# A change to a kernel

A Trainium2 kernel in raw Bass. Each change is traced through the code before it is run; then its result is given, and at the end why.

## The inputs

From the reference program:

~~~python
kernel_name = 'mk_macaron_d1_jaxref_r8_068b1b'
_drawn_inputs = setup_inputs
def setup_inputs(seed: int=0):
    np.random.seed(seed)
    _w = jnp.asarray
    def _L0_attn_setup():
        import jax, jax.numpy as jnp
        import numpy as np
        HEADS = 16
        PHI = (1.0 + np.sqrt(5.0)) / 2.0
        def phi_bias(L):
            pos = jnp.arange(L, dtype=jnp.float32) * PHI % 1.0
            dist = jnp.abs(pos[:, None] - pos[None, :])
            return jnp.log(jnp.exp(-dist) + 1e-08)
        key = jax.random.key(seed)
        k1, k2, k3, k4 = jax.random.split(key, 4)
        B, L, D = (2, 256, 128)
        x = jax.random.normal(k1, (B, L, D), dtype=jnp.float32)
        w_qkv = jax.random.normal(k2, (D, 3 * D), dtype=jnp.float32) * D ** (-0.5)
        w_proj = jax.random.normal(k3, (D, D), dtype=jnp.float32) * D ** (-0.5)
        b_proj = jax.random.normal(k4, (D,), dtype=jnp.float32) * 0.01
        return {'x': x, 'w_qkv': w_qkv, 'w_proj': w_proj, 'b_proj': b_proj}
    _L0_attn_in = _L0_attn_setup()
    def _L0_ffn_setup():
        import jax, jax.numpy as jnp
        import numpy as np
        DIM = 128
        HIDDEN = 512
        E = 8
        B, S = (2, 512)
        key = jax.random.key(seed)
        ks = jax.random.split(key, 8)
        sd = 1.0 / np.sqrt(DIM)
        sh = 1.0 / np.sqrt(HIDDEN)
        return {'x': jax.random.normal(ks[0], (B, S, DIM), dtype=jnp.float32), 'router_w': jax.random.uniform(ks[1], (DIM, E), jnp.float32, -sd, sd), 'router_b': jax.random.uniform(ks[2], (E,), jnp.float32, -sd, sd), 'w1': jax.random.uniform(ks[3], (E, DIM, 2 * HIDDEN), jnp.float32, -sd, sd), 'b1': jax.random.uniform(ks[4], (E, 2 * HIDDEN), jnp.float32, -sd, sd), 'w2': jax.random.uniform(ks[5], (E, HIDDEN, DIM), jnp.float32, -sh, sh), 'b2': jax.random.uniform(ks[6], (E, DIM), jnp.float32, -sh, sh)}
    _L0_ffn_in = _L0_ffn_setup()
    _d = {'L0_attn_x': _L0_attn_in['x'], 'L0_attn_w_qkv': _L0_attn_in['w_qkv'], 'L0_attn_w_proj': _L0_attn_in['w_proj'], 'L0_attn_b_proj': _L0_attn_in['b_proj'], 'L0_ffn_router_w': _L0_ffn_in['router_w'], 'L0_ffn_router_b': _L0_ffn_in['router_b'], 'L0_ffn_w1': _L0_ffn_in['w1'], 'L0_ffn_b1': _L0_ffn_in['b1'], 'L0_ffn_w2': _L0_ffn_in['w2'], 'L0_ffn_b2': _L0_ffn_in['b2']}
    _x0 = _d['L0_attn_x']
    _d['L0_attn_x'] = jax.random.normal(jax.random.fold_in(jax.random.key(seed), 1), (4, 1024, 128), dtype=_x0.dtype)
    del _x0
    return _d
def setup_inputs(seed=0):
    import zlib
    import numpy as np
    out = dict(_drawn_inputs(seed))
    spreads = {}
    factors = {'L0_attn_b_proj': 3.85, 'L0_ffn_b1': 3.219}
    for name, (base, spread) in spreads.items():
        noise = np.random.default_rng([zlib.crc32(name.encode()), seed]).standard_normal(out[name].shape)
        drawn = base * np.exp(spread * noise) if base else spread * noise
        out[name] = jnp.asarray(drawn.astype(out[name].dtype))
    for name, factor in factors.items():
        out[name] = (out[name] * factor).astype(out[name].dtype)
    return out
~~~

## The kernel

This version passes the check below. Parts that the changes do not touch are left out, as marked.

~~~python
from contextlib import ExitStack
import concourse.bass as bass
from concourse import mybir
P = 128
D = 128
B, L = 4, 1024
NTOK = B * L
NT = NTOK // P
HEADS, DH = 16, 8
NHEAD = B * HEADS
E, HID = 8, 512
ET = NT + E - 1
REGION = NTOK + P
SPARE = E - 1
ROW = 2 * D + 1
W1 = 2 * HID + 2 * HID // P
KT = L // P
HALF = 512
# ... lines 19 to 24 left out
SLOTS = 5
PARTS = "mhl", "hml"
STORES = 4
SROWS = 4 * DH
DIMSTEP = HEADS * 2 * L
# ... lines 30 to 36 stand in the diff
ALU = mybir.AluOpType
ACT = mybir.ActivationFunctionType
AX = mybir.AxisListType
F32 = mybir.dt.float32
BF16 = mybir.dt.bfloat16
I32 = mybir.dt.int32
# ... lines 43 to 50 left out
    def sb(self, name, shape, dt=F32):
        return self.ctx.enter_context(self.nc.sbuf_tensor(name, shape, dt))
# ... lines 53 to 56 left out
def scatter_group(nc, pool, d, g, n):
    row = ROW
    for t in range(4 * n, 4 * n + 4):
        pool.indirect_dma_start(
            out=d.sorted[g.turn], out_offset=bass.IndirectOffsetOnAxis(ap=g.pos[:, t:t + 1], axis=0),
            in_=g.rows[:, t * row:(t + 1) * row], in_offset=None).then_inc(g.s_put, 16)
class Plan:
    def __init__(self, m, tag, counts):
        self.cnt, self.pad, self.end, self.step, self.top, self.gap = (
            m.sb(f"{n}_{tag}", [P, E]) for n in ("cnt", "pad", "end", "step", "top", "gap"))
        self.whole = m.sb(f"whole_{tag}", [P, E], I32)
        self.before, self.below = m.sb(f"before_{tag}", [P, ET, E]), m.sb(f"below_{tag}", [P, ET, E])
        self.eidf, self.rows, self.limit = (m.sb(f"{n}_{tag}", [P, ET]) for n in ("eidf", "rows", "limit"))
        self.s_cnt = m.sem(f"s_cnt_{tag}")
        self.counts = counts
def fill_regions(sp, d, turn, done):
    to = bass.AP(tensor=d.sorted[turn].tensor, offset=0, ap=[[ROW, P], [REGION * ROW, E], [1, ROW]])
    rows = bass.AP(tensor=d.padding.tensor, offset=0, ap=[[ROW, P], [P * ROW, E], [1, ROW]])
    sp.dma_start(to, rows).then_inc(done, 16)
def fill_spare(sp, d, turn, done):
    sp.dma_start(d.sorted[turn][E * REGION:, :], d.padding[E * P:, :]).then_inc(done, 16)
def plan_tiles(nc, dve, g, p):
# ... lines 79 to 81 left out
    dve.drain()
    nc.vector.tensor_scalar(p.pad[:], p.cnt[:], float(P - 1), None, ALU.add)
    nc.vector.tensor_scalar(p.top[:], p.cnt[:], -float(P), 0.0, ALU.add, ALU.max)
    dve.drain()
# ... lines 86 to 88 left out
    dve.drain()
# ... lines 90 to 92 left out
    dve.drain()
    nc.vector.tensor_copy(p.pad[:], p.whole[:])
    dve.drain()
    nc.vector.tensor_tensor_scan(p.end[:], g.const[:, C_ONE:C_ONE + E], p.pad[:], 0.0, ALU.mult, ALU.add)
    nc.vector.tensor_scalar(p.step[:], p.pad[:], -1.0, float(REGION), ALU.mult, ALU.add)
    dve.drain()
    nc.vector.tensor_tensor(p.before[:], p.end[:].unsqueeze(1).to_broadcast([P, ET, E]),
                            tile_row.unsqueeze(2).to_broadcast([P, ET, E]), ALU.is_le)
    dve.drain()
    nc.vector.tensor_reduce(p.eidf[:], p.before[:], AX.X, ALU.add)
    nc.vector.tensor_tensor(p.below[:], p.before[:], p.gap[:].unsqueeze(1).to_broadcast([P, ET, E]), ALU.mult)
    dve.drain()
# ... lines 105 to 108 left out
    dve.drain()
    nc.vector.tensor_reduce(p.rows[:], p.before[:], AX.X, ALU.add)
    nc.vector.tensor_scalar(p.limit[:], p.limit[:], p.top[:, 0:1], None, ALU.add)
    dve.drain()
    nc.vector.tensor_tensor(p.rows[:], p.rows[:], tile_row, ALU.add)
    dve.drain()
    nc.vector.tensor_tensor(g.trow[:], p.rows[0:1, :], p.limit[0:1, :], ALU.min)
    nc.vector.tensor_tensor(g.twice[:], p.rows[:], p.limit[:], ALU.subtract)
    dve.drain()
    nc.vector.tensor_scalar(g.twice[:], g.twice[:], g.const[:, C_PART:C_PART + 1], float(NTOK), ALU.is_gt,
                            ALU.mult)
def phase_first(nc, d, g):
    groups = NT // 4
    with ExitStack() as ctx:
# ... lines 123 to 125 left out
        def sb(name, shape, dt=F32):
            return m.sb(f"{name}_first", shape, dt)
        def banks(name):
            return [m.ps(f"{name}{s}_first", [P, HALF]) for s in range(2)]
        stats, mv = sb("stats", [P, 2, 4, 6]), sb("mv", [P, 2, 4, 2])
        var, std, rstd = (sb(n, [P, 2, 4]) for n in ("var", "std", "rstd"))
        xT = sb("xT", [P, 2, HALF])
        psT = banks("psT")
        s_var, s_std, s_xn, s_tp, s_xT, s_used = (
            sem(n) for n in ("var", "std", "xn", "tp", "xT", "used"))
        xn, xt = g.xn, g.xt
        s_src = [sem(f"src{n}") for n in range(groups)]
        psL = banks("psL")
        logit, eq, row = (sb(n, [P, 2, 4, E]) for n in ("logit", "eq", "row"))
        hot, upto = sb("hot", [P, 2, E, 5]), sb("upto", [P, 2, E, 5])
        best, pick, posf = (sb(n, [P, 2, 4]) for n in ("best", "pick", "posf"))
        s_upto, s_rank, s_read, s_pos = sem("upto"), sem("rank"), sem("read"), sem("pos")
# ... lines 143 to 170 left out
        def _(pool):
            pool.wait_ge(g.s_filled["a"], 16)
            for t in range(groups):
                pool.wait_ge(s_pos, t + 1)
# ... lines 175 to 178 left out
        def _(dve):
            def normalise(n):
                s = n % 2
                for j in range(4):
                    last = nc.vector.tensor_scalar(
                        xn[:, 4 * n + j, 0:D], xt[:, 4 * n + j, :],
                        mv[:, s, j, 0:1], rstd[:, s, j:j + 1], ALU.subtract, ALU.mult)
                last.then_inc(s_xn, 1)
            iota = g.const[:, C_IOTA:C_IOTA + E].unsqueeze(1).to_broadcast([P, 4, E])
            for t in range(-2, groups + 1):
                turned, fresh = t + 1, t + 2
                choose = live(t)
                place = live(t - 1)
# ... lines 192 to 197 left out
                if choose:
                    dve.wait_ge(s_used, t + 1)
# ... lines 200 to 202 left out
                if place:
                    dve.wait_ge(s_rank, t)
                    nc.vector.tensor_tensor(row[:, o], hot[:, o, :, 1:5].rearrange("p e j -> p j e"),
                                            psL[o][:, 4 * E:8 * E].rearrange("p (j e) -> p j e", e=E),
                                            ALU.mult).then_inc(s_read, 1)
                dve.drain()
# ... lines 209 to 212 left out
                dve.drain()
                if place:
                    nc.vector.tensor_copy(g.pos[:, 4 * t - 4:4 * t], posf[:, o]).then_inc(s_pos, 1)
# ... lines 216 to 218 left out
                if live(fresh):
                    dve.wait_ge(s_src[fresh], 16)
                    for j in range(4):
                        nc.vector.bn_stats(stats[:, s, j, :], xt[:, 4 * fresh + j, :])
                dve.drain()
# ... lines 224 to 228 left out
                dve.drain()
                if live(fresh):
                    nc.vector.tensor_scalar(var[:, s, :], mv[:, s, :, 1], LN_EPS, None, ALU.add)\
                        .then_inc(s_var, 1)
                if choose:
                    nc.vector.tensor_reduce(pick[:, s], eq[:, s], AX.X, ALU.min)
                    dve.drain()
# ... lines 236 to 239 left out
                    dve.drain()
# ... lines 241 to 244 left out
                if live(fresh):
                    dve.wait_ge(s_std, fresh + 1)
                    nc.vector.reciprocal(rstd[:, s, :], std[:, s, :])
                    dve.drain()
            plan_tiles(nc, dve, g, plan)
        @block.tensor
        def _(pe):
            pe.wait_ge(s_small, 3 * 16)
            def turn(n):
                s = n % 2
                pe.wait_ge(s_xn, n + 1)
                if n >= 2:
                    pe.wait_ge(s_xT, n - 1)
                for j in range(4):
                    last = nc.tensor.transpose(psT[s][:, j * D:(j + 1) * D], xn[:, 4 * n + j, 0:D], g.ident)
                last.then_inc(s_tp, 1)
            def use(n):
                s = n % 2
                pe.wait_ge(s_xT, n + 1)
                if n >= 2:
                    pe.wait_ge(s_read, n - 1)
                for j in range(4):
                    last = nc.tensor.matmul(psL[s][:, j * E:(j + 1) * E], xT[:, s, j * D:(j + 1) * D],
                                            g.wr[:], start=True, stop=True)
                last.then_inc(s_used, 1)
            def rank(n):
                s, at = n % 2, 4 * E
                pe.wait_ge(s_upto, n + 1)
                out = psL[s][:, at:at + 4 * E].rearrange("p (j e) -> p j e", e=E)
                nc.tensor.matmul(out, g.const[:, C_TRI:C_TRI + P],
                                 hot[:, s, :, 1:5].rearrange("p e j -> p j e"), start=True, stop=False)
                nc.tensor.matmul(out, g.const[:, C_ONE:C_ONE + P],
                                 upto[:, s, :, 0:4].rearrange("p e j -> p j e"), start=False,
                                 stop=True).then_inc(s_rank, 1)
                if n == groups - 1:
                    nc.tensor.matmul(psL[1 - s][:, 0:E], g.const[:, C_ONE:C_ONE + P], upto[:, s, :, 4],
                                     start=True, stop=True).then_inc(plan.s_cnt, 1)
# ... lines 282 to 288 left out
        def _(act):
            for t in range(-2, groups + 1):
                n, s = t + 1, (t + 1) % 2
                if live(n):
                    act.wait_ge(s_tp, n + 1)
                    if n >= 2:
                        act.wait_ge(s_used, n - 1)
                    nc.scalar.copy(xT[:, s, :], psT[s][:]).then_inc(s_xT, 1)
                n, s = t + 2, t % 2
                if live(n):
                    act.wait_ge(s_var, n + 1)
                    nc.scalar.activation(std[:, s, :], var[:, s, :], ACT.Sqrt).then_inc(s_std, 1)
def phase_attend(nc, d, g):
    groups = NT // 4
    with ExitStack() as ctx:
# ... lines 304 to 306 left out
        stats, mv = m.sb("stats_attend", [P, 2, 4, 6]), m.sb("mv_attend", [P, 2, 4, 2])
        var, std, rstd = (m.sb(f"{n}_attend", [P, 2, 4]) for n in ("var", "std", "rstd"))
        xn, xT = m.sb("xn_attend", [P, 2, HALF]), m.sb("xT_attend", [P, 2, HALF])
# ... lines 310 to 312 left out
        psT, psV = banks("psT"), banks("psV")
        psQ = [banks(f"psQ{z}") for z in range(2)]
        s_src = [m.sem(f"s_src{n}_attend") for n in range(groups)]
        s_var, s_std, s_xn, s_tp, s_xT = (m.sem(f"s_{n}_attend") for n in ("var", "std", "xn", "tp", "xT"))
# ... lines 317 to 354 left out
        def _(dve):
            nc.vector.tensor_scalar(minus[:], g.ident, -1.0, None, ALU.mult).then_inc(s_prep, 1)
            nc.vector.tensor_scalar(g.wqkv[:, 0:D], g.wqkv[:, 0:D], float(DH) ** -0.5, None, ALU.mult)\
                .then_inc(s_prep, 1)
            for t in range(-2, groups):
                n, s = t + 1, (t + 1) % 2
                if live(n):
                    if n >= 2:
                        dve.wait_ge(s_tp, n - 1)
# ... lines 364 to 369 left out
                if live(n):
# ... lines 371 to 373 left out
                    dve.drain()
                    for j in range(4):
                        nc.vector.bn_aggr(mv[:, s, j, :], stats[:, s, j, :])
                    dve.drain()
                    nc.vector.tensor_scalar(var[:, s, :], mv[:, s, :, 1], LN_EPS, None, ALU.add)\
                        .then_inc(s_var, 1)
# ... lines 380 to 387 left out
                if live(n):
                    dve.wait_ge(s_std, n + 1)
                    nc.vector.reciprocal(rstd[:, s, :], std[:, s, :])
                    dve.drain()
        @block.tensor
        def _(pe):
            pe.wait_ge(s_prep, 2)
            def project(n, z):
                s = n % 2
                if z == 0:
                    pe.wait_ge(s_xT, n + 1)
                if n >= 2:
                    pe.wait_ge(s_lo, 2 * n - 3 + z)
                nc.tensor.matmul(psQ[z][s][:], g.wqkv[:, z * D:(z + 1) * D], xT[:, s, :],
                                 start=True, stop=True).then_inc(s_qk, 1)
            for t in range(-2, groups):
# ... lines 404 to 427 left out
                if live(n):
                    pe.wait_ge(s_xn, n + 1)
                    if n >= 2:
                        pe.wait_ge(s_xT, n - 1)
# ... lines 432 to 434 left out
                    last.then_inc(s_tp, 1)
        @block.scalar
        def _(act):
            for t in range(-2, groups):
                n, s = t + 1, (t + 1) % 2
                if live(n):
                    act.wait_ge(s_tp, n + 1)
                    if n >= 2:
                        act.wait_ge(s_vp, n - 1)
                    nc.scalar.copy(xT[:, s, :], psT[s][:]).then_inc(s_xT, 1)
# ... lines 445 to 449 left out
                if live(n):
                    act.wait_ge(s_var, n + 1)
                    nc.scalar.activation(std[:, s, :], var[:, s, :], ACT.Sqrt).then_inc(s_std, 1)
# ... lines 453 to 461 left out
def phase_experts(nc, d, g, tag):
    to = d.results[tag]
    with ExitStack() as ctx:
# ... lines 465 to 478 left out
        S = {n: m.sem(f"s_{n}{tag}") for n in
             ("xt", "xsT", "w1s", "h", "sig", "hid", "id", "yp", "y", "go")}
# ... lines 481 to 486 left out
        def steps(eng, step):
            for i in range(1 - XBUF, XBUF):
                step(i, i, i, 0)
            with eng.Fori(0, LOOPS) as q:
                for r in range(XBUF, 2 * XBUF):
                    step(q * XBUF + r, r, None, q)
            for i in range(AFTER, T + 1):
                step(i, i, i, 0)
# ... lines 495 to 499 left out
        def _(sp):
            def step(i, r, at, q):
                if live(at, -3):
                    if later(at, -3, XBUF):
                        sp.wait_ge(S["xt"], i)
                        sp.wait_ge(S["id"], i)
                    n = (r + 3) % XBUF
                    row = sp.value_load(g.trow[0:1, bass.ds(i + 3, 1)], min_val=0,
                                        max_val=E * REGION + (SPARE - 1) * P)
                    sp.dma_start(xs[:, n, :], d.sorted[tag][bass.ds(row, P), :]).then_inc(s_xs[n], 16)
            steps(sp, step)
        @block.gpsimd
        def _(pool):
            def step(i, r, at, q):
                if live(at, 1):
                    s = (r + 1) % 2
                    pool.wait_ge(S["y"], i)
                    pool.sem_inc(S["go"], 1)
                    pool.indirect_dma_start(
                        out=to, in_=y[:, s, :], in_offset=None,
                        bounds_check=NTOK - 1, oob_is_err=False,
                        out_offset=bass.IndirectOffsetOnAxis(
                            ap=ids[:, (r + 3) % XBUF:(r + 3) % XBUF + 1], axis=0)).then_inc(s_st[s], 16)
# ... lines 523 to 526 left out
        def _(pe):
            pe.wait_ge(g.s_w, 48)
            def step(i, r, at, q):
# ... lines 530 to 541 left out
                if live(at, -1):
# ... lines 543 to 545 left out
                    nc.tensor.transpose(psX[:, 0:P], xs[:, (r + 1) % XBUF, 0:D], g.ident)\
                        .then_inc(S["xt"], 1)
# ... lines 548 to 559 left out
        def _(dve):
            dve.wait_ge(g.s_w, 48)
            nc.vector.tensor_scalar(g.b2, g.b2, 0.5, None, ALU.mult)
            dve.drain()
            def expert(i):
                return dve.value_load(g.eid[0:1, bass.ds(i, 1)], min_val=0, max_val=E - 1)
            def step(i, r, at, q):
# ... lines 567 to 582 left out
                if live(at, 1):
                    more = xb[:, (r + 3) % XBUF, :]
                    dve.drain()
# ... lines 586 to 606 left out
        def _(act):
            nc.scalar.activation(warm[:], g.const[0:1, 0:1], ACT.Sigmoid)
            def step(i, r, at, q):
                s = r % 2
                if live(at, 0):
                    act.wait_ge(S["h"], 2 * i + 1)
                    if later(at, 0, 2):
                        act.wait_ge(S["hid"], i - 1)
                    for c in range(4):
                        b = 2 * HID + 4 + c
                        last = nc.scalar.activation(sig[:, s, c * P:(c + 1) * P],
                                                    psG[s][:, c * P:(c + 1) * P], ACT.Sigmoid,
                                                    bias=w1s[:, s, b:b + 1])
                    last.then_inc(S["sig"], 1)
                if live(at, -1):
                    act.wait_ge(S["xt"], i + 2)
                    if later(at, -1, 2):
                        act.wait_ge(S["h"], 2 * i)
                    nc.scalar.copy(xsT[:, 1 - s, :], psX[:, 0:P]).then_inc(S["xsT"], 1)
# ... lines 626 to 630 left out
def load_num(sp, d, g, b):
    sums = d.sums.rearrange("(b h) e t -> b h e t", h=HEADS)
    sp.dma_start(g.num[:, b % 2, :], sums[b, :, 0:DH, :]).then_inc(g.s_num_in[b], 16)
# ... lines 634 to 637 left out
def load_rec(sp, d, g, b):
    sp.wait_ge(g.s_rec_out[b], 16)
    each = bass.AP(tensor=d.rec.tensor, offset=b * (HEADS * L), ap=[[L, HEADS], [0, DH], [1, L]])
    sp.dma_start(g.each[:, b % 2, :], each).then_inc(g.s_each[b], 16)
def store_parts(sp, d, g, n, z):
    for slot, parts in (((0, "mhl"), (3, "h")), ((0, "hml"), (3, "hm")))[z]:
        first = g.part[:, n, z, PARTS[z].index(parts), :]
        src = bass.AP(tensor=first.tensor, offset=first.offset,
                      ap=[list(first.ap[0]), [HALF, len(parts)], [1, HALF]])
        to = bass.AP(tensor=d.qk.tensor,
                     offset=n // 2 * BATCHSTEP + slot * SLOTSTEP + z * L + n % 2 * HALF,
                     ap=[[2 * L, P], [SLOTSTEP, len(parts)], [1, HALF]])
        sp.dma_start(to, src).then_inc(g.s_out[n % 2], 16)
def load_max_parts(sp, d, g, head, batch, b):
    at = head * (2 * L) + batch * (BATCHSTEP - DIMSTEP)
    for u in range(4):
        q, k = u // 2 * HALF, L + u % 2 * HALF
        src = bass.AP(tensor=d.qk.tensor, offset=at + q, ap=[[DIMSTEP, SROWS], [k - q, 2], [1, HALF]])
        sp.dma_start(g.maxop[b][32 * u:32 * u + SROWS, :, :], src).then_inc(g.s_mop[b], 16)
def load_parts(sp, d, g, head, batch, b):
    at = head * (2 * L) + batch * (BATCHSTEP - DIMSTEP)
# ... lines 659 to 662 left out
def phase_attention_last(nc, d, g):
    with ExitStack() as ctx:
# ... lines 665 to 673 left out
        osum = [m.sb(f"osum{s}", [P, HALF]) for s in range(2)]
        psS = [m.ps(f"psS{s}", [P, 2, HALF]) for s in range(2)]
        psE = [m.ps(f"psE{s}", [P, HALF]) for s in range(3)]
        psV = m.ps("psV", [P, HALF])
# ... lines 678 to 681 left out
        s_t, s_exp = m.sem("s_t"), m.sem("s_exp")
        s_diag, s_vst = m.sem("s_diag"), m.sem("s_vst")
        s_pv, s_ev = m.sem("s_pv"), m.sem("s_ev")
        s_os = g.s_os
# ... lines 686 to 695 stand in the diff
        pickhead = g.const[:, C_DIAG:C_DIAG + KT * P]
        psO, psT = psS[0][:, 0, :], psS[0][:, 1, :]
        psD = psE[0:2]
        s_aT_last = m.sem("s_aT_late")
        s_pick, s_spread = m.sem("s_pick"), m.sem("s_spread")
        warm = m.sb("warm_last", [1, 1])
        psL = [psS[1][:, n, :] for n in range(2)]
        s_aT, s_o, s_x, s_var, s_std, s_rs, s_xn, s_tp, s_xT = (
            m.sem(f"s_{n}_last") for n in ("aT", "o", "x", "var", "std", "rs", "xn", "tp", "xT"))
        s_used, s_upto, s_rank, s_read, s_pos = (
            m.sem(f"s_{n}_last") for n in ("used", "upto", "rank", "read", "pos"))
        plan = Plan(m, "last", psL[groups % 2])
        block = ctx.enter_context(nc.Block(no_gpsimd_drain=True))
        N = NHEAD
# ... lines 710 to 713 left out
        def steps(eng, step, lo, hi):
            for i in range(lo, NBUF):
                step(i, i, i, 0)
            with eng.Fori(0, N // NBUF - 2) as q:
                for k in range(NBUF, 2 * NBUF):
                    step(q * NBUF + k, k, None, q)
            for i in range(N - NBUF, hi):
                step(i, i, i, 0)
        def live(at, head):
            return at is None or 0 <= at + head < N
        def later(at, head, n):
            return at is None or at + head >= n
        def filled(q, r, head):
            return q + (r + head) // NBUF + 1
        def is_group(n):
            return 0 <= n < groups
# ... lines 730 to 732 left out
        def _(sp):
            def step(i, r, at, q):
# ... lines 735 to 785 left out
            sp.wait_ge(s_diag, 2 * N)
            sp.dma_start(pickhead, d.pickhead).then_inc(s_pick, 16)
            for s in range(2):
                sp.wait_ge(s_os[s], 16 * (N // 2))
# ... lines 790 to 796 left out
        def _(pe):
            pe.wait_ge(s_init, 16 * 2 * NBUF)
            def step(i, r, at, q):
                def weigh(kt):
                    b = r % NBUF
                    for half in range(2):
                        n = 2 * kt + half
                        turn = 16 * b + n
# ... lines 805 to 807 left out
                        if later(at, 0, 1) or n >= BANK_AGE[turn]:
                            pe.wait_ge(s_exp, 16 * i + n + 1 - BANK_AGE[turn])
# ... lines 810 to 847 left out
                for p in range(4):
# ... lines 849 to 853 left out
                    if live(at, 0):
                        weigh(2 * p + 1)
                    if live(at, -1):
                        gather(p)
# ... lines 858 to 867 stand in the diff
                    pe.wait_ge(s_x, n)
                for j in range(4):
                    last = nc.tensor.matmul(psO[:, j * D:(j + 1) * D], aT[:, n % 2, j * D:(j + 1) * D],
                                            g.wproj[:], start=True, stop=True)
                last.then_inc(s_o, 1)
            def turn(n):
                pe.wait_ge(s_xn, n + 1)
                if n >= 1:
                    pe.wait_ge(s_xT, n)
                for j in range(4):
                    last = nc.tensor.transpose(psT[:, j * D:(j + 1) * D], xn[:, 4 * n + j, 0:D], g.ident)
                last.then_inc(s_tp, 1)
            def use(n):
                s = n % 2
                pe.wait_ge(s_xT, n + 1)
                if n >= 2:
                    pe.wait_ge(s_read, n - 1)
                for j in range(4):
                    last = nc.tensor.matmul(psL[s][:, j * E:(j + 1) * E], xT[:, s, j * D:(j + 1) * D],
                                            g.wr[:], start=True, stop=True)
                last.then_inc(s_used, 1)
            def rank(n):
                s, at = n % 2, 4 * E
                pe.wait_ge(s_upto, n + 1)
                out = psL[s][:, at:at + 4 * E].rearrange("p (j e) -> p j e", e=E)
                nc.tensor.matmul(out, g.const[:, C_TRI:C_TRI + P],
                                 hot[:, s, :, 1:5].rearrange("p e j -> p j e"), start=True, stop=False)
                nc.tensor.matmul(out, g.const[:, C_ONE:C_ONE + P],
                                 upto[:, s, :, 0:4].rearrange("p e j -> p j e"), start=False,
                                 stop=True).then_inc(s_rank, 1)
                if n == groups - 1:
# ... lines 899 to 916 stand in the diff
                    pe.wait_ge(g.s_rec, B)
                    pe.wait_ge(s_pick, 16)
                    pe.wait_ge(s_exp, 16 * N)
                for j in range(4):
                    k = 4 * s + j
                    last = nc.tensor.matmul(psD[s][:, j * P:(j + 1) * P], pickhead[:, k * P:(k + 1) * P],
# ... lines 923 to 939 stand in the diff
            for s in range(2):
                nc.vector.memset(vst[s][:, :, DH:VW], 1.0).then_inc(s_one, 1)
            for s in range(2):
                nc.vector.memset(mpart[s][:, 2:4, :], 0.0).then_inc(s_one, 1)
            def step(i, r, at, q):
                for n in range(KT):
                    if at == N - 4 and n in (3, 5):
                        reciprocals(n // 2 - 1)
                    if at == N - 3 and n == 5:
                        reciprocals(2)
                    if n == 2 and live(at, 1):
                        dve.wait_ge(s_mp, i + 2)
                        if later(at, 1, 2):
                            dve.wait_ge(s_mr[(r + 3) % NBUF], 64 * filled(q, r, -1))
                        nc.vector.transpose(mrow[(r + 1) % 2][:],
                                            mpart[(r + 1) % 2][:].rearrange("p a t -> p (a t)"))\
                            .then_inc(s_mt, 1)
                    if live(at, 2):
                        qt = ORDER[n]
                        dve.wait_ge(s_s, 8 * (i + 2) + n + 1)
                        if n == 0 and later(at, 2, 2):
                            dve.wait_ge(s_mp, i + 1)
                        nc.vector.tensor_reduce(nmax[r % 2][:, qt:qt + 1], psS[n % 2][:], AX.XY, ALU.max,
                                                negate=True).then_inc(s_max, 1)
            def reciprocals(b):
                dve.wait_ge(g.s_den_in[b], 16)
                if b >= 2:
# ... lines 967 to 1076 stand in the diff
            def step(i, r, at, q):
                for n in range(16):
                    if live(at, 0):
                        act.wait_ge(s_t, 16 * i + n + 1)
                        if n == 0 and later(at, 0, 2):
# ... lines 1082 to 1086 left out
                        lo = kt * PBLK + half * HALF
                        nc.scalar.activation(prob[r % 2][:, lo:lo + HALF], psE[BANK[16 * (r % NBUF) + n]][:],
# ... lines 1089 to 1095 left out
                    if at is not None and n % 4 == 3:
                        between(at, n // 4)
            def turned(n):
                s = n % 2
                act.wait_ge(s_tp, n + 1)
                if n >= 2:
# ... lines 1102 to 1114 stand in the diff
                                                bias=less[:, s, j:j + 1], scale=rstd[:, s, j:j + 1])
# ... lines 1116 to 1123 stand in the diff
        def _(pool):
            pool.wait_ge(s_one, 5)
            nc.gpsimd.memset(none[:], 0.0)
            pool.drain()
            diag = g.const[:, C_DIAG:C_DIAG + KT * P].rearrange("p (k q) -> p k q", q=P)
            def step(i, r, at, q):
                if live(at, 1):
# ... lines 1131 to 1136 left out
                    nc.gpsimd.tensor_tensor(mp[:, 0, :], nm[:], none[:], ALU.add)
                    pool.drain()
                    nc.gpsimd.tensor_tensor(mp[:, 1, :], nm[:], mp[:, 0, :], ALU.subtract).then_inc(s_mp, 1)
                if live(at, 0):
                    if not live(at, 1):
                        pool.wait_ge(s_pv, i - 1)
# ... lines 1143 to 1148 stand in the diff
                        nc.gpsimd.tensor_tensor(dst, dst, diag[:, 4 * h:4 * h + 4, :],
                                                ALU.mult).then_inc(s_diag, 1)
                        if at is not None:
                            ahead(at, h)
# ... lines 1153 to 1163 stand in the diff
                return bass.AP(tensor=full.tensor, offset=full.offset + 4 * h * (PBLK + P),
                               ap=[list(full.ap[0]), [PBLK + P, 4], [1, P]])
            def divide(n):
                b, c = n // 2, slice(n % 2 * HALF, (n % 2 + 1) * HALF)
                if n % 2 == 0:
                    pool.wait_ge(g.s_num_in[b], 16)
                    pool.wait_ge(g.s_each[b], 16)
                if n >= 2:
                    pool.wait_ge(s_o, n - 1)
# ... lines 1173 to 1179 stand in the diff
                pool.wait_ge(s_pos, t + 1)
                scatter_group(nc, pool, d, g, t)
            pool.wait_ge(g.s_put, 16 * NT)
class Names:
    pass
def build(nc, ins, out):
# ... lines 1186 to 1188 left out
    d.sorted = {turn: nc.dram_tensor(f"sorted_{turn}", (E * REGION + SPARE * P, ROW), F32,
                                     kind="Internal").ap() for turn in "ab"}
# ... lines 1191 to 1193 left out
    d.rec = nc.dram_tensor("reciprocals", (B, HEADS, L), F32, kind="Internal").ap()
    d.qk = nc.dram_tensor("qk_parts", (B, SLOTS, DH, HEADS, 2, L), BF16, kind="Internal").ap()
    with ExitStack() as ctx:
        m = Mem(nc, ctx)
        g.rows = m.sb("rows", [P, NT * ROW])
        g.xn = g.rows[:].rearrange("p (t r) -> p t r", r=ROW)
        g.xt = g.xn[:, :, D + 1:]
# ... lines 1201 to 1208 left out
        g.s_filled = {turn: m.sem(f"s_filled_{turn}") for turn in "ab"}
        g.s_spare = {turn: m.sem(f"s_spare_{turn}") for turn in "ab"}
        g.pos = m.sb("pos", [P, NT], I32)
        g.eid = m.sb("eid", [1, ET], I32)
        g.trow = m.sb("trow", [1, ET], I32)
        g.twice = m.sb("twice", [P, ET])
        def experts(tag):
            g.s_w, g.s_put = m.sem(f"s_w{tag}"), m.sem(f"s_put{tag}")
            g.turn = tag
# ... lines 1218 to 1225 left out
        with ExitStack() as actx:
            am = Mem(nc, actx)
            g.num, g.den = am.sb("num", [P, 2, L]), am.sb("den", [P, 2, P])
            g.each, g.rec = am.sb("each", [P, 2, L]), am.sb("rec", [P, 2, P])
            g.s_num_in, g.s_den_in, g.s_rec_out, g.s_each = (
                [am.sem(f"s_{n}{b}") for b in range(B)] for n in ("num_in", "den_in", "rec_out", "each"))
# ... lines 1232 to 1247 left out
def kernel(L0_attn_x, L0_attn_w_qkv, L0_attn_w_proj, L0_attn_b_proj, L0_ffn_router_w, L0_ffn_router_b,
# ... lines 1249 to 1255 left out
    pos = (np.arange(L, dtype=np.float32) * phi) % np.float32(1.0)
# ... lines 1257 to 1324 left out
~~~

## The check

Each version is built for the chip and then run in the instruction-level simulator with its race detector on. The run must end, and the outputs must be finite and agree with the reference within bounds. A version can fail by a data race, a semaphore race, a deadlock, NaN or inf, wrong values, a read of memory that it has not written, or a refusal by the build. The simulator fills memory that was never written with NaN and refuses most reads of bytes that still belong to an earlier tile.

## Change 1, to the kernel above

~~~diff
--- before.py
+++ after.py
@@ -30,7 +30,7 @@
 SLOTSTEP = DH * DIMSTEP
 BATCHSTEP = SLOTS * SLOTSTEP
 PBLK = L
-LEAD = 2
+LEAD = 3
 XBUF = 4
 NBUF = 4
 LN_EPS = 1e-5
@@ -686,10 +686,10 @@
         groups = NT // 4
         xn, xt = g.xn, g.xt
         aT, xT = m.sb("aT", [P, 2, HALF]), m.sb("xT_last", [P, 2, HALF])
-        stats, mv = m.sb("stats_last", [P, 2, 4, 6]), m.sb("mv_last", [P, 2, 4, 2])
-        var, std, rstd, less = (m.sb(f"{n}_last", [P, 2, 4]) for n in ("var", "std", "rstd", "less"))
-        half_var, root = m.sb("half_var", [P, 4]), m.sb("root", [P, 4])
-        bits = m.sb("bits", [P, 4], I32)
+        stats, mv = m.sb("stats_last", [P, 4, 4, 6]), m.sb("mv_last", [P, 4, 4, 2])
+        var, std, rstd, less = (m.sb(f"{n}_last", [P, 4, 4]) for n in ("var", "std", "rstd", "less"))
+        half_var, root = m.sb("half_var", [P, LEAD, 4]), m.sb("root", [P, LEAD, 4])
+        bits = m.sb("bits", [P, LEAD, 4], I32)
         logit, eq, row = (m.sb(f"{n}_last", [P, 2, 4, E]) for n in ("logit", "eq", "row"))
         hot, upto = m.sb("hot_last", [P, 2, E, 5]), m.sb("upto_last", [P, 2, E, 5])
         best, pick, posf = (m.sb(f"{n}_last", [P, 2, 4]) for n in ("best", "pick", "posf"))
@@ -858,10 +858,10 @@
                     if at is not None:
                         between(at, p)
             def project(n):
-                if n < groups - 2:
+                if n < groups - 3:
                     pe.wait_ge(s_aT, n + 1)
                 else:
-                    pe.wait_ge(s_aT_last, n - (groups - 2) + 1)
+                    pe.wait_ge(s_aT_last, n - (groups - 3) + 1)
                 if n == 0:
                     pe.wait_ge(s_max, 8 * N)
                 if n >= 1:
@@ -899,18 +899,28 @@
                     nc.tensor.matmul(psL[1 - s][:, 0:E], g.const[:, C_ONE:C_ONE + P], upto[:, s, :, 4],
                                      start=True, stop=True).then_inc(plan.s_cnt, 1)
             def between(at, p):
+                if (at, p) == (N - 3, 3):
+                    project(0)
                 if (at, p) == (N - 2, 0):
-                    project(0)
-                if (at, p) == (N - 2, 2):
                     project(1)
+                if (at, p) == (N - 2, 1):
+                    project(2)
                 if (at, p) == (N - 1, 0):
                     turn(0)
                 if (at, p) == (N - 1, 1):
-                    project(2)
+                    use(0)
+                    turn(1)
                 if (at, p) == (N - 1, 2):
-                    use(0)
+                    rank(0)
                 if (at, p) == (N - 1, 3):
-                    turn(1)
+                    use(1)
+                if (at, p) == (N, 0):
+                    turn(2)
+                if (at, p) == (N, 1):
+                    rank(1)
+                    project(3)
+                if (at, p) == (N, 2):
+                    use(2)
             def spread(n):
                 s = n % 2
                 if n == groups - 2:
@@ -923,17 +933,28 @@
                                             g.rec[:, (B - 1) % 2, :], start=True, stop=True)
                 last.then_inc(s_spread, 1)
             steps(pe, step, -2, N + 1)
-            for t in range(0, groups):
-                if is_group(t + 1) and t + 1 >= LEAD:
-                    turn(t + 1)
-                if t == 3:
-                    spread(groups - 2)
-                    spread(groups - 1)
-                if is_group(t + 3):
-                    project(t + 3)
-                if is_group(t + 1):
-                    use(t + 1)
-                rank(t)
+            rank(2)
+            project(4)
+            turn(3)
+            use(3)
+            project(5)
+            rank(3)
+            turn(4)
+            use(4)
+            spread(6)
+            spread(7)
+            rank(4)
+            turn(5)
+            use(5)
+            project(6)
+            rank(5)
+            project(7)
+            turn(6)
+            use(6)
+            turn(7)
+            rank(6)
+            use(7)
+            rank(7)
         @block.vector
         def _(dve):
             nc.vector.memset(psV[:], 0.0).then_inc(s_one, 1)
@@ -967,110 +988,154 @@
                     dve.wait_ge(g.s_rec_out[b - 2], 16)
                 nc.vector.reciprocal(g.rec[:, b % 2, :], g.den[:, b % 2, :]).then_inc(g.s_rec, 1)
             def divide_last(n):
-                if n % 2 == 0:
-                    dve.wait_ge(g.s_num_in[B - 1], 16)
+                b, c = n // 2, slice(n % 2 * HALF, (n % 2 + 1) * HALF)
+                dve.wait_ge(g.s_num_in[b], 16)
                 dve.wait_ge(s_o, n - 1)
-                dve.wait_ge(s_spread, n % 2 + 1)
-                nc.vector.tensor_tensor(aT[:, n % 2, :], g.num[:, (B - 1) % 2, n % 2 * HALF:(n % 2 + 1) * HALF],
-                                        psD[n % 2][:], ALU.mult).then_inc(s_aT_last, 1)
+                if b < B - 1:
+                    dve.wait_ge(g.s_each[b], 16)
+                    each = g.each[:, b % 2, c]
+                else:
+                    dve.wait_ge(s_spread, n % 2 + 1)
+                    each = psD[n % 2][:]
+                nc.vector.tensor_tensor(aT[:, n % 2, :], g.num[:, b % 2, c], each, ALU.mult)\
+                    .then_inc(s_aT_last, 1)
             def new_x(n):
                 dve.wait_ge(s_o, n + 1)
                 nc.vector.tensor_tensor(
                     xt[:, 4 * n:4 * n + 4, :], psO.rearrange("p (j d) -> p j d", d=D),
                     xt[:, 4 * n:4 * n + 4, :], ALU.add).then_inc(s_x, 1)
             def normalise(n):
-                s = n % 2
+                s = n % 4
                 for j in range(4):
                     last = nc.vector.tensor_scalar(
                         xn[:, 4 * n + j, 0:D], xt[:, 4 * n + j, :],
                         mv[:, s, j, 0:1], rstd[:, s, j:j + 1], ALU.subtract, ALU.mult)
                 last.then_inc(s_xn, 1)
-            def inverse_root(s):
-                nc.vector.tensor_scalar(bits[:], var[:, s, :].bitcast(I32), 1, None, ALU.logical_shift_right)
-                nc.vector.tensor_scalar(half_var[:], var[:, s, :], -0.5, None, ALU.mult)
+            def inverse_roots():
+                first, of = rstd[:, 0:LEAD, :], var[:, 0:LEAD, :]
+                nc.vector.tensor_scalar(bits[:], of.bitcast(I32), 1, None, ALU.logical_shift_right)
+                nc.vector.tensor_scalar(half_var[:], of, -0.5, None, ALU.mult)
                 dve.drain()
-                nc.vector.tensor_scalar(rstd[:, s, :].bitcast(I32), bits[:], -1.0, float(0x5f3759df),
+                nc.vector.tensor_scalar(first.bitcast(I32), bits[:], -1.0, float(0x5f3759df),
                                         ALU.mult, ALU.add)
                 for _ in range(3):
                     dve.drain()
-                    nc.vector.tensor_tensor(root[:], rstd[:, s, :], rstd[:, s, :], ALU.mult)
+                    nc.vector.tensor_tensor(root[:], first, first, ALU.mult)
                     dve.drain()
                     nc.vector.tensor_tensor(root[:], root[:], half_var[:], ALU.mult)
                     dve.drain()
-                    nc.vector.scalar_tensor_tensor(out=rstd[:, s, :], in0=root[:], scalar=1.5,
-                                                   in1=rstd[:, s, :], op0=ALU.add, op1=ALU.mult)
+                    nc.vector.scalar_tensor_tensor(out=first, in0=root[:], scalar=1.5,
+                                                   in1=first, op0=ALU.add, op1=ALU.mult)
                 dve.drain()
-            steps(dve, step, -2, N - 1)
             iota = g.const[:, C_IOTA:C_IOTA + E].unsqueeze(1).to_broadcast([P, 4, E])
-            for t in range(-2, groups + 1):
-                turned, fresh, ahead = t + 1, t + 2, t + 3
-                choose = is_group(t)
-                place = is_group(t - 1)
-                s, o = t % 2, (t + 1) % 2
-                if is_group(turned) and turned < LEAD:
-                    normalise(turned)
-                if choose:
-                    dve.wait_ge(s_used, t + 1)
+            def statistics(n):
+                for j in range(4):
+                    nc.vector.bn_stats(stats[:, n % 4, j, :], xt[:, 4 * n + j, :])
+            def moments(n):
+                for j in range(4):
+                    nc.vector.bn_aggr(mv[:, n % 4, j, :], stats[:, n % 4, j, :])
+            def variance(n):
+                nc.vector.tensor_scalar(var[:, n % 4, :], mv[:, n % 4, :, 1], LN_EPS, None, ALU.add)\
+                    .then_inc(s_var, 1)
+            def turn_of(choose=None, place=None, fresh=None):
+                if choose is not None:
+                    s, o = choose % 2, (choose + 1) % 2
+                    dve.wait_ge(s_used, choose + 1)
                     nc.vector.tensor_tensor(
                         logit[:, s], psL[s][:, 0:4 * E].rearrange("p (j e) -> p j e", e=E),
                         g.br[:].unsqueeze(1).to_broadcast([P, 4, E]), ALU.add)
-                dve.drain()
-                if choose:
+                    dve.drain()
                     nc.vector.tensor_reduce(best[:, s], logit[:, s], AX.X, ALU.max)
-                if is_group(fresh):
+                if fresh is not None:
                     new_x(fresh)
                 dve.drain()
-                if groups - 2 <= ahead < groups:
-                    divide_last(ahead)
-                if choose:
+                if choose is not None:
                     nc.vector.tensor_tensor(eq[:, s], logit[:, s],
                                             best[:, s].unsqueeze(2).to_broadcast([P, 4, E]), ALU.is_equal)
-                if is_group(fresh):
-                    for j in range(4):
-                        nc.vector.bn_stats(stats[:, s, j, :], xt[:, 4 * fresh + j, :])
-                if place:
-                    dve.wait_ge(s_rank, t)
-                    nc.vector.tensor_tensor(row[:, o], hot[:, o, :, 1:5].rearrange("p e j -> p j e"),
-                                            psL[o][:, 4 * E:8 * E].rearrange("p (j e) -> p j e", e=E),
+                if fresh is not None:
+                    statistics(fresh)
+                if place is not None:
+                    w = place % 2
+                    dve.wait_ge(s_rank, place + 1)
+                    nc.vector.tensor_tensor(row[:, w], hot[:, w, :, 1:5].rearrange("p e j -> p j e"),
+                                            psL[w][:, 4 * E:8 * E].rearrange("p (j e) -> p j e", e=E),
                                             ALU.mult).then_inc(s_read, 1)
                 dve.drain()
-                if place:
-                    nc.vector.tensor_reduce(posf[:, o], row[:, o], AX.X, ALU.add)
-                if choose:
+                if place is not None:
+                    nc.vector.tensor_reduce(posf[:, w], row[:, w], AX.X, ALU.add)
+                if choose is not None:
                     nc.vector.tensor_tensor(eq[:, s], eq[:, s], iota, ALU.mult)
-                if is_group(fresh):
-                    for j in range(4):
-                        nc.vector.bn_aggr(mv[:, s, j, :], stats[:, s, j, :])
+                if fresh is not None:
+                    moments(fresh)
                 dve.drain()
-                if is_group(fresh):
-                    nc.vector.tensor_scalar(var[:, s, :], mv[:, s, :, 1], LN_EPS, None, ALU.add)\
-                        .then_inc(s_var, 1)
-                if place:
-                    nc.vector.tensor_copy(g.pos[:, 4 * t - 4:4 * t], posf[:, o]).then_inc(s_pos, 1)
-                if choose:
+                if place is not None:
+                    nc.vector.tensor_copy(g.pos[:, 4 * place:4 * place + 4], posf[:, w]).then_inc(s_pos, 1)
+                if fresh is not None:
+                    variance(fresh)
+                if choose is not None:
                     nc.vector.tensor_reduce(pick[:, s], eq[:, s], AX.X, ALU.min)
                     dve.drain()
                     nc.vector.tensor_tensor(hot[:, s, :, 1:5].rearrange("p e j -> p j e"), iota,
                                             pick[:, s].unsqueeze(2).to_broadcast([P, 4, E]), ALU.is_equal)
-                    nc.vector.tensor_copy(hot[:, s, :, 0], upto[:, o, :, 4] if t else
+                    nc.vector.tensor_copy(hot[:, s, :, 0], upto[:, o, :, 4] if choose else
                                           g.const[:, C_BASE:C_BASE + E])
                     dve.drain()
                     nc.vector.tensor_tensor_scan(
                         upto[:, s].rearrange("p e j -> p (e j)"), g.const[:, C_CARRY:C_CARRY + 5 * E],
                         hot[:, s].rearrange("p e j -> p (e j)"), 0.0, ALU.mult, ALU.add)\
                         .then_inc(s_upto, 1)
-                if ahead == groups - 3:
-                    reciprocals(B - 1)
-                if is_group(fresh) and fresh < LEAD:
+                if fresh is not None:
+                    v = fresh % 4
+                    dve.wait_ge(s_std, fresh + 1 - LEAD)
+                    nc.vector.reciprocal(rstd[:, v, :], std[:, v, :])
                     dve.drain()
-                    inverse_root(s)
-                elif is_group(fresh):
-                    dve.wait_ge(s_std, fresh + 1 - LEAD)
-                    nc.vector.reciprocal(rstd[:, s, :], std[:, s, :])
-                    dve.drain()
-                    nc.vector.scalar_tensor_tensor(out=less[:, s, :], in0=mv[:, s, :, 0], scalar=-1.0,
-                                                   in1=rstd[:, s, :], op0=ALU.mult, op1=ALU.mult)\
+                    nc.vector.scalar_tensor_tensor(out=less[:, v, :], in0=mv[:, v, :, 0], scalar=-1.0,
+                                                   in1=rstd[:, v, :], op0=ALU.mult, op1=ALU.mult)\
                         .then_inc(s_rs, 1)
+                dve.drain()
+            steps(dve, step, -2, N - 2)
+            new_x(0)
+            step(N - 2, 2, N - 2, 0)
+            dve.drain()
+            statistics(0)
+            for n in range(1, LEAD):
+                new_x(n)
+                dve.drain()
+                statistics(n)
+            dve.drain()
+            for n in range(LEAD):
+                moments(n)
+            dve.drain()
+            for n in range(LEAD):
+                variance(n)
+            dve.drain()
+            inverse_roots()
+            normalise(0)
+            normalise(1)
+            dve.wait_ge(s_tp, 1)
+            nc.vector.tensor_copy(xT[:, 0, :], psT).then_inc(s_xT, 1)
+            normalise(2)
+            turn_of(choose=0)
+            turn_of(place=0)
+            turn_of(choose=1)
+            turn_of(place=1)
+            turn_of(fresh=3)
+            divide_last(5)
+            turn_of(choose=2)
+            turn_of(place=2, fresh=4)
+            turn_of(choose=3, fresh=5)
+            turn_of(place=3)
+            turn_of(choose=4)
+            reciprocals(3)
+            turn_of(place=4)
+            divide_last(6)
+            divide_last(7)
+            turn_of(choose=5)
+            turn_of(place=5, fresh=6)
+            turn_of(fresh=7)
+            turn_of(choose=6)
+            turn_of(place=6, choose=7)
+            turn_of(place=7)
             plan_tiles(nc, dve, g, plan)
         @block.scalar
         def _(act):
@@ -1102,13 +1167,17 @@
                     act.wait_ge(s_used, n - 1)
                 nc.scalar.copy(xT[:, s, :], psT).then_inc(s_xT, 1)
             def between(at, p):
-                if (at, p) == (N - 1, 1):
-                    turned(0)
+                if (at, p) == (N - 1, 2):
+                    turned(1)
                 if (at, p) == (N, 3):
-                    turned(1)
+                    turned(2)
                     nc.scalar.activation(warm[:], g.const[0:1, 0:1], ACT.Sqrt)
+                    deviation(LEAD)
+            def deviation(n):
+                act.wait_ge(s_var, n + 1)
+                nc.scalar.activation(std[:, n % 4, :], var[:, n % 4, :], ACT.Sqrt).then_inc(s_std, 1)
             def normalise(n):
-                s = n % 2
+                s = n % 4
                 act.wait_ge(s_rs, n + 1 - LEAD)
                 for j in range(4):
                     last = nc.scalar.activation(xn[:, 4 * n + j, 0:D], xt[:, 4 * n + j, :], ACT.Identity,
@@ -1116,8 +1185,8 @@
                 last.then_inc(s_xn, 1)
             steps(act, step, -1, 66)
             for n in range(LEAD, groups):
-                act.wait_ge(s_var, n + 1)
-                nc.scalar.activation(std[:, n % 2, :], var[:, n % 2, :], ACT.Sqrt).then_inc(s_std, 1)
+                if n > LEAD:
+                    deviation(n)
                 normalise(n)
                 turned(n)
         @block.gpsimd
@@ -1143,6 +1212,8 @@
                     nc.gpsimd.tensor_copy(
                         vst[r % 2][:, :, 0:DH].unsqueeze(1),
                         g.v[:, bass.ds(i, 1), :, :]).then_inc(s_vst, 1)
+                    if at == N - 2:
+                        divide(2)
                     for h in range(2):
                         pool.wait_ge(s_exp, 16 * i + 8 * (h + 1))
                         dst = diag_blocks(prob[r % 2], h)
@@ -1153,11 +1224,9 @@
             def ahead(at, h):
                 if at == N - 3:
                     divide(h)
-                if (at, h) == (N - 2, 1):
-                    divide(2)
+                if (at, h) == (N - 2, 0):
+                    divide(3)
                 if (at, h) == (N - 1, 0):
-                    divide(3)
-                if (at, h) == (N - 1, 1):
                     divide(4)
             def diag_blocks(pr, h):
                 full = pr[:, 0:P]
@@ -1173,7 +1242,6 @@
                 nc.gpsimd.tensor_tensor(aT[:, n % 2, :], g.num[:, b % 2, c], g.each[:, b % 2, c], ALU.mult)\
                     .then_inc(s_aT, 1)
             steps(pool, step, -1, 64)
-            divide(5)
             pool.wait_ge(g.s_filled["b"], 16)
             pool.wait_ge(g.s_spare["b"], 16)
             for t in range(groups):
~~~

### Trace

1. Hunks in order.
- `LEAD` goes 2→3.
- `stats/mv/var/std/rstd/less` get 4 slots; `half_var/root/bits` get a `LEAD` axis.
- `project` switches to `s_aT_last` from group 5 (groups = 8).
- PE `between` moves `project`/`turn`/`use`/`rank` into steps N-3..N (N = 64); its tail loop becomes a written list.
- DVE: `divide_last` also takes batch 2; `inverse_roots` does three groups at once; `turn_of` replaces the loop; step N-2 is called by hand; DVE writes `xT[:, 0]`.
- ACT: `turned(1)`, `turned(2)` and `deviation(3)` sit in `between`; slots are `n % 4`.
- Pool: `divide(2..4)` move earlier and `divide(5)` leaves.

2. Space and operands. The growth is a few hundred bytes per partition. `bits[:]` and `var[:, 0:LEAD, :]` are both [P,3,4]. `divide_last` has at most one PSUM input (`psD`), and `new_x` has one (`psO`). DVE may read PSUM `psT` for the new copy. All are legal.

3. project(0) at (N-3,3). It waits `s_aT` 1 and `s_max` 8N. The last maxima come from DVE step N-3 (`live(at, 2)` with head 63), which needs scores the PE issued before this `between`. `divide(0)` is in Pool step N-3 after `s_exp` 16(N-3)+8, from weights of p = 0, 1. DVE `new_x(0)` then waits `s_o` 1. No cycle here.

4. The hand call `step(N - 2, 2, N - 2, 0)`. In `steps`, the tail passes `r = i`, so r would be 62. Parities and `% NBUF` agree for 2 and 62. `filled(q, r, -1)` does not: 61//4+1 = 16 against 1//4+1 = 1. The wait on `s_mr[1]` falls from 1024 to 64 and protects nothing now. Can the transpose overwrite `mrow[1]` while the DMAs of head 61 still read it?

The same step first waits `s_mp` 64. Pool issues that increment in step 62, after step 61 waited `s_exp` 16·61+16, the finished exponentials of head 61. Those exponentials take their scores from head 61's weighing, which must have head 61's maxima in place. Besides, `new_x(0)` on `s_o` 1 follows PE's step 61 weighing. If PE's `s_mr` wait stands in the left-out lines before weighing, as the use of the maxima requires, the dropped wait is implied. The exact PE line is not printed. This is the riskiest point, though the printed chain orders it.

5. Steps N-2 and N-1, for a cycle. project(1) needs `s_aT` 2 and `s_x` 1 from `new_x(0)`: both are earlier. Pool step N-2 raises `s_mp`, copies `vst`, and does `divide(2)` on `s_o` 1. DVE step N-2 then passes, and `new_x(1)` on `s_o` 2 gives `s_x` 2. project(2) at (N-2,1) has `s_aT` 3 and `s_x` 2. `divide(3)` waits `s_o` 2, met by project(1), and the h = 1 diagonal needs only later PE weights.

DVE reaches `new_x(2)` on `s_o` 3, three variances, and `normalise(0)` and `(1)`. turn(0) gets `s_xn` 1, and the DVE copy on `s_tp` 1 gives `s_xT` 1. use(0) and turn(1) run on it. ACT `turned(1)` waits `s_tp` 2. rank(0) waits `s_upto` 1 from `turn_of(choose=0)`, whose `s_used` 1 is met. use(1) waits `s_xT` 2. All progress.

6. Two engines now increment `s_xT`: can ACT's meet a wait meant for DVE's? ACT waits `s_tp` 2; turn(1) itself waited `s_xT` 1. The DVE increment therefore precedes ACT's. Likewise `s_xn`: ACT's first waits `s_rs` 1, raised by DVE in `turn_of(fresh=3)` after its three, and that call's waits follow turn(2)'s `s_tp` 3, hence `s_xn` 3. `s_aT` stays Pool only (5 in total) and `s_aT_last` DVE only (3). Closed.

7. Step N. turn(2) has `s_xn` 3 and `s_xT` 2; rank(1) has `s_upto` 2; project(3) has `s_aT` 4 and `s_x` 3. use(2) at (N,2) waits `s_xT` 3 from ACT `turned(2)` at (N,3). Would ACT first wait for PE's gather(3) of step N? ACT runs to 65, one step beyond PE, which fits an evacuation two heads back; those lines are left out. `turned(2)` needs `s_tp` 3 and `s_used` 1, both earlier. `deviation(3)` waits `s_var` 4, from `new_x(3)` on `s_o` 4, before PE blocks. No printed cycle.

8. The tail, engine against engine.
- DVE fresh=3 gets `s_std` 1; divide_last(5) waits `s_o` 4, so project(3) has released `aT[:, 1]`. choose=2 has `s_used` 3.
- PE rank(2), project(4) (`s_aT` 5, `s_x` 4), turn(3) (`s_xn` 4 through `s_rs` 1), use(3) (`s_read` 2).
- place=2/fresh=4 needs `s_rank` 3 and `s_o` 5. project(5) needs `s_aT_last` 1 and `s_x` 5. choose=3/fresh=5 raises `s_upto` 4 before waiting `s_std` 3; rank(3) and turn(4) let ACT reach deviation(5).
- use(4), then choose=4, `reciprocals(3)` and `s_rec` 4 release both spreads. divide_last(6) and (7) wait `s_o` 5 and 6 and `s_spread` 1 and 2. project(6) has `s_aT_last` 2 and `s_x` 6; project(7) has 3 and 7.
- fresh=7 waits `s_std` 5; ACT gets there through turn(6), which needs only `s_xn` 7 and `s_xT` 6.
- The last call has choose=7 on `s_used` 8 and place=6 on `s_rank` 7; PE issues rank(6) before use(7). No circle.

9. Reuse of buffers. choose=n always follows place=n-2, so `hot`, `upto` and `psL` slots are free; use(n) waits `s_read` n-1. Slot 3 of `less`/`rstd` is rewritten for group 7 after `s_std` 5, whose `deviation(7)` follows `turned(3)`, itself behind `s_xn` 4. `var[:, 3]` waits on `s_std` 1. `psO` (`psS[0]` bank 0) and `psT` (bank 1) are separate banks, so DVE reading one while PE writes the other is not the bank collision that the Trainium skill's PSUM page describes. `psL[0]` takes the counts only after `s_upto` 8, and DVE's place=6 read precedes that with drains.

10. DVE order within itself. The skill's VectorE page warns that a same-engine read after write is not safe unaided. After `new_x`, `statistics`, `moments`, `variance` and every Newton operation there is a `dve.drain()`. `turn_of` ends in a drain, and posf→pos, eq→pick and pick→hot each have one. Closed.

11. Earlier divides. divide(2) now precedes head 62's diagonals and divide(4) precedes head 63's second. Their `s_num_in` and `s_each` come from SP lines left out; nothing printed makes those loads wait for the diagonals, since `s_diag` 2N stands only before `pickhead`.

12. Weighing. The only real slip is the 64 in place of 1024, which is redundant through `s_mp` 64 and `s_exp`. Every printed count balances, and slots and banks are guarded. The residual risk is the unseen SP order and the weakened `s_mr` wait. The forecast is a pass, with a data race on `mrow` as the leading alternative.

Verdict before the run: it passes the check (chance of passing: 71 in 100).

### Result

The version passed the check. It also gave the right result on a Trainium2 chip.

## Why change 1 passed

A near version failed with a data race:

~~~text
RaceCondition: Single-core race (core 0)
READ(rows) without proper synchronization with prior op WRITE(rows) which is DVE instruction #1243, but this READ is only synchronized with DVE instructions through #1242.
Prior Instruction I-5748 : DVE TensorTensor wait:S[s_o_last]>=1 out=[dt.float32@rows_set+129:[[8224, 128], [257, 4], [1, 128]]] in=[dt.float32@psS0_set:[[1024, 128], [1, 512]], dt.float32@rows_set+129:[[8224, 128], [257, 4], [1, 128]]] op=AluOpType.add  update:S[s_x_last]++1
Current Instruction I-5752 : DVE BNStats out=[dt.float32@stats_last_set:[[96, 128], [1, 6]]] in=[dt.float32@rows_set+129:[[8224, 128], [1, 128]]] 
~~~

From that version to this one:

~~~diff
--- before.py
+++ after.py
@@ -1097,4 +1097,5 @@
             new_x(0)
             step(N - 2, 2, N - 2, 0)
+            dve.drain()
             statistics(0)
             for n in range(1, LEAD):
~~~

The easiest place to break is the join around the hand-called `step(N - 2, 2, N - 2, 0)`. `new_x(0)` now runs before that step and writes `xt[:, 0:4, :]`; `statistics(0)` reads the same bytes after it. On head 62 the step issues one Vector instruction, the `transpose` at `n == 2`, because `live(at, 2)` is 64 < 64 and false. Its waits, `s_mp` and `s_mr`, say nothing about `new_x(0)` having finished. Only the `dve.drain()` before `statistics(0)` orders the write before the read.

The near version lacks that one line. Its message names the pair: I-5748, the `TensorTensor` that waits `s_o_last` >= 1, raises `s_x_last` and writes `rows` at +129 (D + 1, where `xt` starts), and I-5752, the `BNStats` that reads from +129. The read is ordered only through DVE #1242, and the write is #1243.

The rule comes from the message: program order on the Vector queue does not order a read after a write. The Trainium skill's VectorE page agrees that the flush between operations does not make this safe, but adds that one intervening DVE operation removed the staleness it measured, so whether the near version would go wrong on a chip is not run. Groups 1 and 2 have their own drain between `new_x(n)` and `statistics(n)`, and `turn_of` drains after `new_x(fresh)`.

The trace in hindsight. The forecast was right. Step 10 decided it: it applied the same-engine rule and found drains after `new_x`, though it did not quote the one after `step(N - 2, 2, N - 2, 0)` on which the near version turned. One slip is in step 8: the call with choose=7 and place=6 is the last but one, since `turn_of(place=7)` follows it; its argument is not affected. The recounts hold: 64 in place of 1024 for `s_mr[1]`, `s_aT` 5, `s_aT_last` 3, `s_std` 5 for group 7. Step 12's leading worry, the weakened `s_mr` wait, is in the passing version; the detector reported no race on `mrow`. Steps 4, 7 and 11 leaned on left-out lines (PE's `s_mr` wait, ACT's evacuation, SP's loads); the pass settles those for the check, and the chip run gave the right result.

To carry over. When a change hoists a Vector write ahead of another block of work and leaves its reader after that block, check for a drain or a semaphore wait that covers that write before the read; instructions in between with waits on other events do not order the pair for the checker.
